# A change to a kernel

A Trainium2 kernel in Tile for eight cores. Each change is traced through the code before it is run; then its result is given, and at the end why.

## The inputs

From the reference program:

~~~python
kernel_name = 'mk_vit_tower_cls_d1_tok_img1024_r4_01a92c'
~~~

The reference program's inputs, by name, type and shape, before any split over the cores:

~~~text
x: bfloat16 [16, 96, 96, 3]
cls_tok: bfloat16 [1, 1, 256]
L0_tok_W_proj: bfloat16 [256, 768]
L0_tok_b_proj: bfloat16 [256]
L0_tok_pos_emb: bfloat16 [36, 256]
L0_attn_Wq: bfloat16 [256, 256]
L0_attn_Wk: bfloat16 [256, 256]
L0_attn_Wv: bfloat16 [256, 256]
L0_attn_Wo: bfloat16 [256, 256]
L0_attn_bo: bfloat16 [256]
L0_attn_betas: bfloat16 [1, 4, 1, 1]
L0_attn_mem: bfloat16 [4, 64, 64]
L0_attn_z: bfloat16 [4, 64, 1]
L0_ffn_ln_gamma: bfloat16 [256]
L0_ffn_ln_beta: bfloat16 [256]
L0_ffn_router_w: bfloat16 [8, 256]
L0_ffn_w12: bfloat16 [8, 2048, 256]
L0_ffn_w3: bfloat16 [8, 256, 1024]
~~~

## The kernel

This version passes the check below.

~~~python
from concourse import mybir
F32 = mybir.dt.float32
BF = mybir.dt.bfloat16
F32R = mybir.dt.float32r
ET = mybir.EngineType
ALU = mybir.AluOpType
ACTF = mybir.ActivationFunctionType
AX = mybir.AxisListType
T = 74
TP = 80
NR = 8
D = 256
CAP = 185
CW = 186
ST = (93, 92)
S0 = (0, 93)
NEG = -1.0e30
EPS = 1e-5
def input_shard_spec():
    e = ("core_a", "core_b", "hbm")
    return {
        "x": (e, None, None, None),
        "L0_ffn_w12": (e, None, None),
        "L0_ffn_w3": (e, None, None),
    }
def kernel(tc, ins, outs):
    nc = tc.nc
    V, A, P, G, SP = nc.vector, nc.scalar, nc.tensor, nc.gpsimd, nc.sync
    out = outs[0][:, :, :]
    ins = {k: v[tuple(slice(None) for _ in v.shape)] for k, v in ins.items()}
    with tc.sbuf_pool(name="const", bufs=1) as cp, tc.psum_pool(name="ptr", bufs=2) as ptr, \
            tc.psum_pool(name="pf", bufs=5) as pf, \
            tc.psum_pool(name="pw", bufs=1) as pwm, \
            tc.manual_schedule(engines={ET.PE, ET.Activation, ET.DVE}):
        def sb(shape, dt, name):
            return cp.tile(shape, dt, name=name)
        def pst(cols):
            return ptr.tile([128, cols], F32, name="tr")
        def psf(cols):
            return pf.tile([128, cols], F32, name="f")
        def pairs(ap):
            return ap.bitcast(F32)
        def asel(t_ap, pattern, op, fill, base, cm):
            G.affine_select(out=t_ap, in_=t_ap, pattern=pattern, compare_op=op, fill=fill, base=base,
                            channel_multiplier=cm)
        x = ins["x"]
        wp = sb([128, 2, 768], BF, "wp")
        wpv = ins["L0_tok_W_proj"].rearrange("(o p) d -> p o d", p=128)
        xp = sb([72, 768], BF, "xp")
        def xload(eng, j):
            eng.dma_start(out=xp[12 * j:12 * j + 12, :].rearrange("p (a f) -> p a f", a=16),
                          in_=x[:, :, 16 * j:16 * j + 16, :].rearrange("b (i a) q c -> (b i) a (q c)", a=16))
        def wload(key, name, pat="(o p) d -> p o d"):
            t = sb([128, 2, D], BF, name)
            SP.dma_start(out=t[:], in_=ins[key].rearrange(pat, **({"j": 2} if "j" in pat else {"p": 128})))
            return t
        zer = sb([128, 512], BF, "zer")
        idf = sb([128, 128], F32, "idf")
        idb = sb([128, 128], BF, "idb")
        amat = sb([128, D], BF, "amat")
        st1 = sb([T, 9], F32, "st1")
        st2 = sb([T, 9], F32, "st2")
        pt = [sb([128, 2, 37], F32, "pt%d" % c) for c in range(3)]
        sel = sb([128, 2, 37], BF, "sel")
        mw = sb([T, 452], BF, "mw")
        mask = mw[:, 0:4 * T].rearrange("p (h k) -> p h k", h=4)
        maskT = sb([T, 4, T], BF, "maskT")
        qz = sb([128, 2, 2, T], F32R, "qz")
        rz = sb([128, 2, T], F32, "rz")
        rb = sb([128, T], F32, "rb")
        nid = sb([T, T], F32, "nid")
        onf = sb([128, 128], F32, "onf")
        mzf = sb([128, 2, 130], F32, "mzf")
        mt = sb([128, 2, 64], BF, "mt")
        zt = sb([128, 2], BF, "zt")
        bom = sb([128, D + 16], BF, "bom")
        hbx = sb([T, 16], F32, "hbx")
        selb = sb([128, T], BF, "selb")
        vx = sb([T, 4, 66], F32R, "vx")
        tri = sb([128, 128], BF, "tri")
        trj = sb([128, 128], BF, "trj")
        iota = sb([128, CW], BF, "iota")
        rI = sb([128, 5, 129], BF, "rI")
        xf = sb([TP, D], BF, "xf")
        msk = sb([TP, 8], BF, "msk")
        wgt = sb([TP, 8], BF, "wgt")
        A.preload_act_table_set("natural_log_exp_and_others")
        V.memset(zer[:], 0.0)
        V.memset(idf[:], 0.0)
        V.memset(amat[:], 0.0)
        V.memset(sel[:], 0.0)
        V.memset(mw[:], 0.0)
        V.memset(maskT[:], 0.0)
        for c in range(3):
            V.memset(pt[c][:], 0.0)
        V.memset(bom[:], 0.0)
        V.memset(st1[:], 0.0)
        V.memset(st1[:, 8:9], D * EPS)
        V.memset(st2[:], 0.0)
        V.memset(st2[:, 8:9], D * EPS * EPS / (1.0 + EPS))
        V.memset(onf[:], 1.0 / D)
        V.memset(selb[:], 0.0)
        V.memset(selb[0:1, :], 1.0)
        V.memset(vx[:].bitcast(F32), 1.0)
        V.memset(rz[:], 0.0)
        V.memset(mzf[:], 0.0)
        V.memset(tri[:], 1.0)
        V.memset(trj[:], 1.0)
        V.memset(xf[:], 0.0)
        V.memset(msk[:], 0.0)
        V.memset(wgt[:], 0.0)
        gbb = [sb([128, 2], BF, "gbb%d" % i) for i in range(3)]
        betab = sb([128, 4], BF, "betab")
        with tc.manual_schedule(engines={ET.Pool, ET.SP}):
            xload(G, 4)
            xload(G, 5)
            asel(idf[:], [[-1, 128]], ALU.not_equal, 1.0, 0, 1)
            asel(sel[0:37], [[0, 2], [-1, 37]], ALU.not_equal, 1.0, 0, 1)
            asel(mask, [[0, 4], [-1, T]], ALU.is_ge, NEG, 0, 1)
            asel(sel[0:38], [[0, 2], [-1, 37]], ALU.is_ge, 1.0, 37000, -1000)
            asel(mask[:, :, 0:37], [[0, 4], [0, 37]], ALU.is_ge, NEG, 36, -1)
            asel(maskT[:], [[0, 4], [1, T]], ALU.is_ge, NEG, 0, -1)
            asel(maskT[:, :, 37:T], [[0, 4], [0, 37]], ALU.is_ge, NEG, -37, 1)
            for i, k in enumerate(("L0_ffn_ln_gamma", "L0_ffn_ln_beta", "L0_attn_bo")):
                G.dma_start(out=gbb[i][:], in_=ins[k].rearrange("(p j) -> p j", j=2))
            SP.dma_start(out=wp[:], in_=wpv)
            for j in range(4):
                xload(SP, j)
            SP.dma_start(out=amat[1:37, :], in_=ins["L0_tok_pos_emb"])
            SP.dma_start(out=amat[0:1, :], in_=ins["cls_tok"].rearrange("a b d -> (a b) d"))
            SP.dma_start(out=amat[37:38, :], in_=ins["L0_tok_b_proj"].unsqueeze(0))
            wq = wload("L0_attn_Wq", "wq")
            wk = wload("L0_attn_Wk", "wk")
            rw = sb([NR, D], BF, "rw")
            SP.dma_start(out=rw[:], in_=ins["L0_ffn_router_w"])
            wv = wload("L0_attn_Wv", "wv")
            wo = wload("L0_attn_Wo", "wo", "(p j) d -> p j d")
            mem = ins["L0_attn_mem"].rearrange("(c q) d e -> q d c e", q=2)
            for q in range(2):
                SP.dma_start(out=mt[64 * q:64 * q + 64], in_=mem[q])
            SP.dma_start(out=zt[:], in_=ins["L0_attn_z"].rearrange("(c q) d o -> (q d) (c o)", q=2))
            SP.dma_start(out=bom[0:1, 0:D], in_=ins["L0_attn_bo"].unsqueeze(0))
            SP.dma_start(out=betab[:], in_=ins["L0_attn_betas"].rearrange("a h b c -> (a h b c)").partition_broadcast(128))
            w12 = sb([128, 2, 8, D], BF, "w12")
            w12v = ins["L0_ffn_w12"].rearrange("e (u p o) d -> p (e u) o d", u=2, p=128)
            for u in range(2):
                SP.dma_start(out=w12[:, u], in_=w12v[:, u])
            w3 = sb([128, 2, 1024], BF, "w3")
            SP.dma_start(out=w3[:], in_=ins["L0_ffn_w3"].rearrange("e (o p) f -> p (e o) f", p=128))
            gcf = sb([128, 2, 2], F32, "gcf")
            asel(tri[:], [[1, 128]], ALU.is_gt, 0.0, 0, -1)
            asel(trj[:], [[1, 128]], ALU.is_ge, 0.0, 0, -1)
            G.iota(iota[:], [[1, CW]], base=0, channel_multiplier=0, allow_small_or_imprecise_dtypes=True)
            G.memset(iota[:, CAP:CW], -5.0)
            for i in range(2):
                G.tensor_copy(out=gcf[:, i, :], in_=gbb[i][:])
            G.tensor_copy(out=rI[:, :, 0:128], in_=idf[:].unsqueeze(1).to_broadcast([128, 5, 128]))
            for q in range(2):
                rows = slice(64 * q, 64 * q + 64)
                G.tensor_copy(out=mzf[rows, :, 64 * q:64 * q + 64], in_=mt[rows])
                G.tensor_copy(out=mzf[rows, :, 128 + q:129 + q], in_=zt[rows].unsqueeze(2))
        V.tensor_copy(out=idb[:], in_=idf[:])
        V.tensor_scalar(out=nid[:], in0=idf[0:T, 0:T], scalar1=-1.0, scalar2=None, op0=ALU.mult)
        idr = sb([T, T], F32R, "idr")
        G.tensor_copy(out=idr[:], in_=idf[0:T, 0:T])
        ge = sb([128, 8], F32, "ge")
        wm = pwm.tile([128, 512], F32, name="wm")
        def warm(n, cols=256):
            for _ in range(n):
                P.matmul(wm[:, 0:cols], lhsT=zer[:, 0:128], rhs=zer[:, 0:cols], start=True, stop=True)
        wpt = [sb([128, D], F32, "wpt%d" % c) for c in range(3)]
        pse = [pst(512), pst(512), psf(512)]
        hp = psf(512)
        P.matmul(hp[0:T, 0:D + 16], lhsT=zer[:, 0:T], rhs=zer[:, 0:D + 16], start=True, stop=False)
        warm(2 * 5)
        for c in range(3):
            for o in range(2):
                P.transpose(out=pse[c][:, o * 128:(o + 1) * 128], in_=pairs(wp[:, o, :])[:, c * 128:(c + 1) * 128], identity=idf[:])
            (A.copy if c else V.tensor_copy)(out=wpt[c][:], in_=pse[c][:, 0:256])
        xps = [psf(512), psf(512), psf(512)]
        for c in range(3):
            P.transpose(out=xps[c][:, 0:72], in_=pairs(xp[:])[:, c * 128:(c + 1) * 128], identity=idf[0:72, 0:72])
        for c in range(3):
            V.tensor_copy(out=pt[c][:, :, 1:37].rearrange("p b (i j) -> p b i j", j=6),
                          in_=xps[c][:, 0:72].rearrange("p (j b i) -> p b i j", j=6, b=2))
        sc = psf(512)
        P.matmul(sc[:, 0:452], lhsT=idb[0:T, :], rhs=mw[:], start=True, stop=True)
        lts = [pt[c][:].rearrange("p b n -> p (b n)").bitcast(BF).rearrange("p (n j) -> p n j", j=2) for c in range(3)]
        rts = [wpt[c][:].bitcast(BF).rearrange("p (n j) -> p n j", j=2) for c in range(3)]
        for c in range(3):
            lt, rt = lts[c], rts[c]
            for j in range(2):
                P.matmul(hp[0:T, 0:D], lhsT=lt[:, :, j], rhs=rt[:, :, j], start=False, stop=False)
        P.matmul(hp[0:T, 0:D], lhsT=sel[:].rearrange("p b n -> p (b n)"), rhs=amat[:], start=False, stop=True)
        def wT(name, extra=0):
            t = sb([128, D + extra], F32, name)
            return t, t[:].bitcast(BF).rearrange("p (n j) -> p n j", j=2)
        wqt, wqb = wT("wqt")
        wkt, wkb = wT("wkt")
        wvt, wvb = wT("wvt", 16)
        def wtr(src):
            ps = pst(512)
            for o in range(2):
                P.transpose(out=ps[:, o * 128:(o + 1) * 128], in_=pairs(src[:, o, :]), identity=idf[:])
            return ps
        mv1 = sb([T, 2], F32, "mv1")
        lv1 = sb([T, 1], F32, "lv1")
        r1 = sb([T, 1], F32, "r1")
        rwt = sb([128, 2, 8], BF, "rwt")
        rwg = sb([128, 2, 8], F32, "rwg")
        rwc = sb([128, 2, 8], F32, "rwc")
        V.bn_stats(out=st1[:, 0:6], in_=hp[0:T, 0:D])
        V.bn_aggr(out=mv1[:], in_=st1[:])
        for jd in range(2):
            hT1 = sc[:, 300 + jd * T:300 + (jd + 1) * T]
            for c in range(3):
                for j in range(2):
                    P.matmul(hT1, lhsT=rts[c][:, jd::2, j], rhs=lts[c][:, :, j], start=False, stop=False, skip_group_check=True)
            P.matmul(hT1, lhsT=amat[:, jd::2], rhs=sel[:].rearrange("p b n -> p (b n)"), start=False, stop=False, skip_group_check=True)
        pq = wtr(wq)
        prw = wm[:, 256:512]
        for j in range(2):
            P.matmul(prw[:, j * 8:j * 8 + 8], lhsT=rw[:, j::2], rhs=idb[0:8, 0:8], start=True, stop=True)
        P.matmul(sc[:, 300:300 + 2 * T], lhsT=mv1[:, 0:1].to_broadcast([T, 128]), rhs=nid[:].unsqueeze(1).to_broadcast([T, 2, T]),
                 start=False, stop=True, skip_group_check=True)
        pk = wtr(wk)
        V.tensor_copy(out=wqt[:], in_=pq[:, 0:D])
        A.activation(out=lv1[:], in_=mv1[:, 1:2], func=ACTF.Ln)
        A.activation(out=r1[:], in_=lv1[:], func=ACTF.Exp, scale=-0.5)
        xh = sb([128, 2, T], BF, "xh")
        xl = sb([128, 2, T], BF, "xl")
        xpsv = sc[:, 300:300 + 2 * T].rearrange("p (j n) -> p j n", j=2)
        V.tensor_copy(out=xh[:], in_=xpsv)
        rp = wm[:, 384:384 + T]
        P.matmul(rp, lhsT=r1[:].to_broadcast([T, 128]), rhs=idf[0:T, 0:T], start=True, stop=True)
        A.copy(out=wkt[:], in_=pk[:, 0:D])
        A.copy(out=rb[:], in_=rp)
        V.tensor_tensor(out=xl[:], in0=xpsv, in1=xh[:], op=ALU.subtract)
        for q in range(2):
            V.tensor_copy(out=rz[64 * q:64 * q + 64, q, :], in_=rb[64 * q:64 * q + 64])
        V.tensor_copy(out=rwt[:], in_=prw[:, 0:16].rearrange("p (j n) -> p j n", j=2))
        V.tensor_tensor(out=rwg[:], in0=rwt[:], in1=gbb[0][:].unsqueeze(2).to_broadcast([128, 2, 8]), op=ALU.mult)
        wox = sb([128, 2, D + 16], F32R, "wox")
        sT = psf(512)
        qp = psf(512)
        kp = psf(512)
        for w, dst in ((wqb, qp), (wkb, kp)):
            for i, xx in enumerate((xh, xl)):
                for c in range(2):
                    for j in range(2):
                        P.matmul(dst[:, c * T:(c + 1) * T], lhsT=w[:, c * 128:(c + 1) * 128, j], rhs=xx[:, j, :],
                                 start=(i == 0 and c == 0 and j == 0), stop=(i == 1 and c == 1 and j == 1))
        pm = prw[:, 16:24]
        for j in range(2):
            P.matmul(pm, lhsT=onf[:], rhs=rwg[:, j, :], start=(j == 0), stop=(j == 1))
        P.matmul(sT[0:T, 0:4 * T], lhsT=idb[0:T, 0:T], rhs=maskT[:].rearrange("p h k -> p (h k)"), start=True, stop=False)
        pv = wtr(wv)
        A.copy(out=wvt[:, 0:D], in_=pv[:, 0:D])
        kT = sb([128, 2, T], F32R, "kT")
        eq = sb([128, 2, T], F32, "eq")
        qs = sb([128, 2, T], F32, "qs")
        qpv = qp[:, 0:2 * T].rearrange("p (c n) -> p c n", c=2)
        V.tensor_tensor(out=qz[:], in0=qpv.unsqueeze(1).to_broadcast([128, 2, 2, T]), in1=rz[:].unsqueeze(2).to_broadcast([128, 2, 2, T]), op=ALU.mult)
        V.tensor_tensor(out=kT[:], in0=kp[:, 0:2 * T].rearrange("p (c n) -> p c n", c=2), in1=rb[:].unsqueeze(1).to_broadcast([128, 2, T]), op=ALU.mult)
        V.tensor_tensor(out=qs[:], in0=qpv, in1=rb[:].unsqueeze(1).to_broadcast([128, 2, T]), op=ALU.mult)
        V.tensor_tensor(out=rwc[:], in0=rwg[:], in1=pm.unsqueeze(1).to_broadcast([128, 2, 8]), op=ALU.subtract)
        rhv = [wvb[:, D + 8 * t:D + 8 * t + 8, :].rearrange("p n j -> p j n") for t in range(2)]
        G.tensor_copy(out=rhv[0], in_=rwc[:])
        G.tensor_tensor(out=rhv[1], in0=rwc[:], in1=rhv[0], op=ALU.subtract)
        A.activation(out=eq[:], in_=qs[:], func=ACTF.Exp)
        A.activation(out=ge[:, 0:4], in_=betab[:], func=ACTF.Exp, scale=-1.0)
        A.activation(out=ge[:, 4:8], in_=betab[:], func=ACTF.Exp, scale=1.0)
        for h in (0, 2, 1, 3):
            P.matmul(sc[0:T, h * T:(h + 1) * T], lhsT=qz[:, h % 2, h // 2, :], rhs=kT[:, h // 2, :], start=False, stop=True, skip_group_check=True)
        for h in (0, 2, 1, 3):
            P.matmul(sT[0:T, h * T:(h + 1) * T], lhsT=kT[:, h // 2, :], rhs=qz[:, h % 2, h // 2, :], start=False, stop=False)
        G.tensor_scalar(out=ge[:], in0=ge[:], scalar1=1.0, scalar2=1.0e30, op0=ALU.add, op1=ALU.min)
        G.tensor_copy(out=vx[:, :, 64:65], in_=ge[0:T, 4:8].unsqueeze(2))
        nm = sb([T, 4], BF, "nm")
        sq = sb([128, 2, T], F32, "sq")
        V.tensor_reduce(out=nm[:], in_=sc[0:T, 0:4 * T].rearrange("p (h k) -> p h k", h=4), axis=AX.X, op=ALU.max, negate=True)
        V.tensor_scalar(out=eq[:], in0=eq[:], scalar1=1.0, scalar2=None, op0=ALU.min)
        V.scalar_tensor_tensor(out=sq[:], in0=qs[:], scalar=0.0, in1=eq[:], op0=ALU.max, op1=ALU.add)
        vp = psf(512)
        for n, (xx, j) in enumerate(((xh, 0), (xh, 1), (xl, 0), (xl, 1))):
            P.matmul(vp[0:T, 0:D], lhsT=xx[:, j, :], rhs=wvb[:, 0:D, j], start=(n == 0), stop=(n == 3))
        for h in range(4):
            P.matmul(sT[0:T, h * T:(h + 1) * T], lhsT=nm[:, h:h + 1].to_broadcast([T, T]), rhs=idb[0:T, 0:T], start=False, stop=(h == 3))
        pw = pst(512)
        pwv = pw[:].rearrange("p (c n j) -> p c n j", c=2, j=2)
        for c in range(2):
            for j in range(2):
                P.matmul(pwv[:, c, :, j], lhsT=wo[:, j, c * 128:(c + 1) * 128], rhs=idb[:], start=True, stop=True)
        pT = sb([T, 4, T], F32R, "pT")
        A.activation(out=pT[:], in_=sT[0:T, 0:4 * T].rearrange("p (h k) -> p h k", h=4), func=ACTF.Exp)
        V.tensor_scalar(out=vx[:, :, 0:64], in0=vp[0:T, 0:D].rearrange("p (h e) -> p h e", h=4), scalar1=r1[:], scalar2=None, op0=ALU.mult)
        A.copy(out=wox[:, :, 0:D], in_=pw[:].rearrange("p (c n) -> p c n", c=2))
        am = [psf(512), pst(512)]
        zv = sc[0:T, 448:452].rearrange("p (c q) -> p c q", c=2)
        for c in range(2):
            P.matmul(zv[:, c, :], lhsT=sq[:, c, :], rhs=mzf[:, c, 128:130], start=True, stop=True)
        P.matmul(am[0][0:T, 0:128], lhsT=sq[:, 0, :], rhs=mzf[:, 0, 0:128], start=True, stop=True)
        av = psf(512)
        avv = av[0:T, 0:264].rearrange("p (h e) -> p h e", h=4)
        for h in range(4):
            P.matmul(avv[:, h, :], lhsT=pT[:, h, :], rhs=vx[:, h, :], start=True, stop=True)
        for n, (xx, j) in enumerate(((xh, 0), (xh, 1), (xl, 0), (xl, 1))):
            P.matmul(vp[0:T, D:D + 16], lhsT=xx[:, j, :], rhs=wvb[:, D:D + 16, j], start=(n == 0), stop=(n == 3))
        pmt = prw[:, 64:96]
        for c in range(2):
            for j in range(2):
                P.matmul(pmt[:, c * 16:c * 16 + 16], lhsT=wo[:, j, c * 128:(c + 1) * 128], rhs=wvb[:, D:D + 16, j], start=(j == 0), stop=(j == 1))
        P.matmul(am[1][0:T, 0:128], lhsT=sq[:, 1, :], rhs=mzf[:, 1, 0:128], start=True, stop=True)
        pc = prw[0:T, 32:40]
        for j in range(2):
            P.matmul(pc, lhsT=gbb[1][:, j:j + 1].to_broadcast([128, T]), rhs=rwt[:, j, :], start=(j == 0), stop=(j == 1))
        cbc = sb([T, 8], F32, "cbc")
        mts = sb([128, 2, 8], F32, "mts")
        den = sb([T, 2, 2], F32, "den")
        oa = [sb([T, 128], F32R, "oa%d" % c) for c in range(2)]
        V.scalar_tensor_tensor(out=den[:], in0=zv, scalar=1e-6, in1=ge[0:T, 0:4].rearrange("p (c q) -> p c q", c=2),
                               op0=ALU.add, op1=ALU.mult)
        V.reciprocal(out=den[:], in_=den[:])
        for c in range(2):
            for q in range(2):
                A.activation(out=oa[c][:, 64 * q:64 * q + 64], in_=am[c][0:T, 64 * q:64 * q + 64], func=ACTF.Copy, scale=den[:, c, q:q + 1])
        w12t = [[sb([128, 4, 128], F32, "w12t%d%d" % (u, g)) for g in range(2)] for u in range(2)]
        def f12(u, g, late=0):
            ps = pst(512)
            def tr(o):
                P.transpose(out=ps[:, o * 128:(o + 1) * 128], in_=pairs(w12[:, u, 4 * g + o, :]), identity=idf[:])
            for o in range(4 - late):
                tr(o)
            def ev(eng):
                eng(out=w12t[u][g][:].rearrange("p o n -> p (o n)"), in_=ps[:])
            return (ev, tr) if late else ev
        w12b = [[w12t[u][g][:].bitcast(BF).rearrange("p o (n j) -> p o n j", j=2) for g in range(2)] for u in range(2)]
        w3t = [sb([128, 2, D], F32, "w3t%d" % g) for g in range(2)]
        w3v = [pairs(w3[:, o, :]).rearrange("p (n q) -> p q n", q=4) for o in range(2)]
        def f3(g):
            ps = (pst if g else psf)(512)
            for c in range(2):
                for o in range(2):
                    P.transpose(out=ps[:, c * 256 + o * 128:c * 256 + (o + 1) * 128], in_=w3v[o][:, 2 * g + c, :], identity=idf[:])
            def ev(eng, cs=slice(0, 2)):
                eng(out=w3t[g][:, cs, :], in_=ps[:].rearrange("p (c n) -> p c n", c=2)[:, cs, :])
            return ev
        w3b = [w3t[g][:].bitcast(BF).rearrange("p c (n j) -> p c n j", j=2) for g in range(2)]
        rs = sb([T, 4], F32, "rs")
        oq = sb([T, 4, 64], F32R, "oq")
        V.reciprocal(out=rs[:], in_=avv[:, :, 64])
        V.tensor_reduce(out=mts[:], in_=pmt.rearrange("p (c t n) -> p c n t", c=2, t=2), axis=AX.X, op=ALU.add)
        G.tensor_copy(out=wox[:, :, D:D + 8], in_=mts[:])
        G.tensor_tensor(out=wox[:, :, D + 8:D + 16], in0=mts[:], in1=wox[:, :, D:D + 8].bitcast(F32), op=ALU.subtract)
        V.tensor_tensor(out=oq[:], in0=avv[:, :, 0:64], in1=rs[:].unsqueeze(2).to_broadcast([T, 4, 64]), op=ALU.mult)
        V.tensor_copy(out=cbc[:], in_=pc)
        V.tensor_copy(out=hbx[:], in_=vp[0:T, D:D + 16])
        h2 = hp
        e0, tr0 = f12(0, 0, 1)
        ot = psf(512)
        oT = sb([128, 2, T], F32R, "oT")
        oqf = oq[:].rearrange("p h e -> p (h e)")
        for n, (src, c) in enumerate(((oa[0][:], 0), (oqf[:, 0:128], 0), (oqf[:, 128:256], 1), (oa[1][:], 1))):
            P.matmul(ot[:, c * T:(c + 1) * T], lhsT=src, rhs=idr[:], start=(n == 0), stop=(n == 3))
        tr0(3)
        A.copy(out=oT[:], in_=ot[:, 0:2 * T].rearrange("p (c n) -> p c n", c=2))
        for j in range(2):
            P.matmul(h2[0:T, D:D + 16], lhsT=gbb[2][:, j:j + 1].to_broadcast([128, T]), rhs=wvb[:, D:D + 16, j], start=False, stop=True, skip_group_check=True)
        P.matmul(h2[0:T, 0:D + 16], lhsT=selb[:], rhs=bom[:], start=False, stop=True, skip_group_check=True)
        P.matmul(h2[0:T, D:D + 16], lhsT=idf[0:T, 0:T], rhs=hbx[:], start=False, stop=True, skip_group_check=True)
        e0(A.copy)
        for c in range(2):
            P.matmul(h2[0:T, 0:D + 16], lhsT=oT[:, c, :], rhs=wox[:, c, :], start=False, stop=True, skip_group_check=True)
        e1 = f12(1, 0)
        e2 = f12(0, 1)
        mv2 = sb([T, 2], F32, "mv2")
        lv2 = sb([T, 1], F32, "lv2")
        r2 = sb([T, 1], F32, "r2")
        nmr = sb([T, 1], F32, "nmr")
        lr = sb([T, 8], F32, "lr")
        lg = sb([T, 8], F32, "lg")
        m8 = sb([T, 8], F32, "m8")
        V.bn_stats(out=st2[:, 0:6], in_=h2[0:T, 0:D])
        V.bn_aggr(out=mv2[:], in_=st2[:])
        A.activation(out=lv2[:], in_=mv2[:, 1:2], func=ACTF.Ln, scale=1.0 + EPS)
        A.activation(out=r2[:], in_=lv2[:], func=ACTF.Exp, scale=-0.5)
        e2(A.copy)
        V.tensor_reduce(out=lr[:], in_=h2[0:T, D:D + 16].rearrange("p (t n) -> p n t", t=2), axis=AX.X, op=ALU.add)
        e1(V.tensor_copy)
        V.scalar_tensor_tensor(out=lg[:], in0=lr[:], scalar=r2[:], in1=cbc[:, 0:8], op0=ALU.mult, op1=ALU.add)
        V.tensor_scalar(out=nmr[:], in0=mv2[:, 0:1], scalar1=r2[:], scalar2=-1.0, op0=ALU.mult, op1=ALU.mult)
        V.tensor_scalar(out=lg[:], in0=lg[:], scalar1=1.0e4, scalar2=-1.0e4, op0=ALU.min, op1=ALU.max)
        A.activation(out=xf[0:T, :], in_=h2[0:T, 0:D], func=ACTF.Identity, scale=r2[:], bias=nmr[:])
        V.max(out=m8[:], in_=lg[:])
        V.tensor_scalar(out=msk[0:T, :], in0=lg[:], scalar1=m8[:, 1:2], scalar2=None, op0=ALU.is_ge)
        dl = sb([T, 8], F32, "dl")
        ex = sb([T, 8], F32, "ex")
        me = sb([T, 8], F32, "me")
        ssum = sb([T, 1], F32, "ssum")
        V.tensor_scalar(out=dl[:], in0=lg[:], scalar1=m8[:, 0:1], scalar2=None, op0=ALU.subtract)
        A.activation(out=ex[:], in_=dl[:], func=ACTF.Exp)
        A.preload_act_table(ACTF.Silu)
        V.scalar_tensor_tensor(out=me[:], in0=lg[:], scalar=m8[:, 1:2], in1=ex[:], op0=ALU.is_ge, op1=ALU.mult, accum_out=ssum[:])
        V.tensor_scalar(out=ssum[:], in0=ssum[:], scalar1=1e-12, scalar2=None, op0=ALU.add)
        xall = sb([128, 5, D], BF, "xall")
        rall = sb([128, 5], BF, "rall")
        wall = sb([128, 5], BF, "wall")
        con = [sb([128, NR, T], BF, "con%d" % h) for h in range(2)]
        rcv = [sb([128, NR, T], BF, "rcv%d" % h) for h in range(2)]
        fin = [sb([T, 128], BF, "fin%d" % h) for h in range(2)]
        fall = sb([T, NR, D], BF, "fall")
        with tc.collective(replica_groups=[list(range(8))],
                           shared_outs=[xall[:], rall[:], wall[:], rcv[0][:], rcv[1][:], fall[:]], sems=7) as cc:
            s0, s1, s2, s3, s4, s5, s6 = cc.sems
            cc.remote_dma_broadcast_einops(rall[:], msk[:], remote_sem=s1, rearrange="R (p c) S -> S (R p) c", sizes={"c": 5})
            cc.remote_dma_broadcast_einops(xall[:], xf[:], remote_sem=s0, repeat="R (p c) f -> S (R p) c f", sizes={"c": 5})
            V.reciprocal(out=ssum[:], in_=ssum[:])
            V.tensor_scalar(out=wgt[0:T, :], in0=me[:], scalar1=ssum[:], scalar2=None, op0=ALU.mult)
            cc.remote_dma_broadcast_einops(wall[:], wgt[:], remote_sem=s5, rearrange="R (p c) S -> S (R p) c", sizes={"c": 5})
            e3 = f12(1, 1)
            e5 = f3(1)
            warm(2, 256)
            e3(A.copy)
            e5(A.copy)
            cc.wait_inc(s1, 16, acquire=[rall[:]])
            pp = psf(512)
            for c in range(4, -1, -1):
                P.matmul(pp[:, 0:c + 1], lhsT=tri[:], rhs=rall[:, c:c + 1].to_broadcast([128, c + 1]), start=(c == 4), stop=False)
                if c < 4:
                    P.matmul(pp[:, c + 1:5], lhsT=trj[:], rhs=rall[:, c:c + 1].to_broadcast([128, 4 - c]), start=False, stop=(c == 0))
            posm = sb([128, 5], F32, "posm")
            S = [sb([128, CW], BF, "S%d" % r) for r in range(5)]
            V.scalar_tensor_tensor(out=posm[:], in0=rall[:], scalar=-1000.0, in1=pp[:, 0:5], op0=ALU.mult, op1=ALU.add)
            xg = [psf(512), psf(512)]
            e4 = f3(0)
            warm(0, 128)
            for r in range(5):
                V.tensor_scalar(out=S[r][:], in0=iota[:], scalar1=posm[:, r:r + 1], scalar2=1000.0, op0=ALU.subtract, op1=ALU.is_equal)
                if r == 0:
                    cc.wait_inc(s0, 16, acquire=[xall[:]])
                    cc.wait_inc(s5, 16, acquire=[wall[:]])
                for j in range(2):
                    P.matmul(xg[j][:, 0:CW], lhsT=xall[:, r, j::2], rhs=S[r][:], start=(r == 0), stop=(r == 4))
            G.tensor_copy(out=rI[:, :, 128:129], in_=wall[:].unsqueeze(2))
            xgs = sb([128, 2, CW], BF, "xgs")
            V.tensor_scalar(out=xgs[:, 0, :], in0=xg[0][:, 0:CW], scalar1=gcf[:, 0, 0:1], scalar2=gcf[:, 1, 0:1], op0=ALU.mult, op1=ALU.add)
            A.activation(out=xgs[:, 1, :], in_=xg[1][:, 0:CW], func=ACTF.Identity, scale=gcf[:, 0, 1:2], bias=gcf[:, 1, 1:2])
            hT = [sb([128, 2, CW], BF, "hT%d" % c) for c in range(4)]
            sg = [sb([128, 2, CW], F32, "sg%d" % c) for c in range(4)]
            PT = [sb([ST[s], NR, TP], BF, "PT%d" % s) for s in range(2)]
            def gu(c):
                gp, up = psf(512), (psf, pst, pst, psf)[c](512)
                for dst, u in ((gp, 0), (up, 1)):
                    for k in range(2):
                        for j in range(2):
                            o = 2 * c + k
                            P.matmul(dst[:, k * CW:(k + 1) * CW], lhsT=w12b[u][o // 4][:, o % 4, :, j], rhs=xgs[:, j, :], start=(j == 0), stop=(j == 1))
                A.activation(out=sg[c][:].rearrange("p k n -> p (k n)"), in_=gp[:, 0:2 * CW], func=ACTF.Silu)
                V.tensor_tensor(out=hT[c][:].rearrange("p k n -> p (k n)"), in0=up[:, 0:2 * CW],
                                in1=sg[c][:].rearrange("p k n -> p (k n)"), op=ALU.mult)
            wp8 = [sb([ST[s], 5], F32, "wp8%d" % s) for s in range(2)]
            ws = [sb([ST[s], 1], F32, "ws%d" % s) for s in range(2)]
            def ptt(s, g):
                pb = wm if s and g else (psf if s else pst)(512)
                c0, m = 3 * g, 3 - g
                pv = pb[0:ST[s], 0:129 * m].rearrange("p (c n) -> p c n", c=m)
                for c in range(m):
                    P.matmul(pv[:, c, :], lhsT=S[c0 + c][:, S0[s]:S0[s] + ST[s]], rhs=rI[:, c0 + c, :], start=True, stop=True)
                cpy = A.copy if s else V.tensor_copy
                cpy(out=PT[s][:].rearrange("p r (n c) -> p c r n", c=5)[:, c0:c0 + m],
                    in_=pv[:, :, 0:128].rearrange("p c (r n) -> p c r n", r=NR))
                cpy(out=wp8[s][:, c0:c0 + m].unsqueeze(2), in_=pv[:, :, 128:129])
            for s in range(2):
                for g in range(2):
                    ptt(s, g)
            gu(0)
            e4(A.copy, slice(0, 1))
            gu(1)
            e4(A.copy, slice(1, 2))
            gu(2)
            gu(3)
            h2s = sb([T, D], F32, "h2s")
            A.copy(out=h2s[:], in_=h2[0:T, 0:D])
            for s in range(2):
                V.tensor_reduce(out=ws[s][:], in_=wp8[s][:], axis=AX.X, op=ALU.add)
            ysb = [[sb([ST[s], 128], BF, "ysb%d%d" % (h, s)) for s in range(2)] for h in range(2)]
            yp = [[psf(512), psf(512)] for h in range(2)]
            ny = [[0, 0], [0, 0]]
            def ymm(h, s, c):
                for k in range(2):
                    P.matmul(yp[h][s][0:ST[s], 0:128], lhsT=hT[c][:, k, S0[s]:S0[s] + ST[s]], rhs=w3b[c // 2][:, c % 2, h * 128:h * 128 + 128, k],
                             start=(ny[h][s] == 0), stop=(ny[h][s] == 7))
                    ny[h][s] += 1
            for c in range(3):
                for s in range(2):
                    ymm(0, s, c)
            ymm(1, 0, 0)
            ymm(1, 1, 0)
            ymm(0, 0, 3)
            ymm(0, 1, 3)
            for c in range(1, 4):
                for s in range(2):
                    ymm(1, s, c)
            for h in range(2):
                for s in range(2):
                    if s:
                        A.activation(out=ysb[h][s][:], in_=yp[h][s][0:ST[s], 0:128], func=ACTF.Copy, scale=ws[s][:])
                    else:
                        V.tensor_scalar(out=ysb[h][s][:], in0=yp[h][s][0:ST[s], 0:128], scalar1=ws[s][:], scalar2=None, op0=ALU.mult)
            for h in range(2):
                ops = [pst(512), pst(512)] if h else [psf(512), wm]
                for g in range(2):
                    for s in range(2):
                        P.matmul(ops[g][:, 0:4 * T], lhsT=ysb[h][s][:], rhs=PT[s][:, 4 * g:4 * g + 4, 0:T], start=(s == 0), stop=(s == 1))
                    (A.copy if g else V.tensor_copy)(out=con[h][:, 4 * g:4 * g + 4, :].rearrange("p r n -> p (r n)"), in_=ops[g][:, 0:4 * T])
            for h in range(2):
                cc.remote_dma_broadcast_einops(rcv[h][:], con[h][:], remote_sem=(s2, s3)[h], rearrange="R p S n -> S p R n")
            warm(4, 256)
            for h in range(2):
                fp = psf(512)
                cc.wait_inc((s2, s3)[h], 16, acquire=[rcv[h][:]])
                for r in range(NR):
                    P.matmul(fp[0:T, 0:128], lhsT=rcv[h][:, r, :], rhs=idb[:], start=(r == 0), stop=(r == NR - 1))
                V.tensor_tensor(out=fin[h][:], in0=fp[0:T, 0:128], in1=h2s[:, h * 128:(h + 1) * 128], op=ALU.add)
                cc.remote_dma_broadcast_einops(fall[:, :, h * 128:(h + 1) * 128], fin[h][:], remote_sem=(s4, s6)[h], repeat="R p f -> S p R f")
            cc.wait_inc(s4, 16, acquire=[fall[:]])
            cc.wait_inc(s6, 16, acquire=[fall[:]])
        SP.dma_start(out=out.rearrange("b t d -> (b t) d").rearrange("(r p) d -> p r d", p=T), in_=fall[:])
~~~

## The check

Each version is built for the chip and then run in the instruction-level simulator with its race detector on. The run must end, and the outputs must be finite and agree with the reference within bounds. A version can fail by a data race, a semaphore race, a deadlock, NaN or inf, wrong values, a read of memory that it has not written, or a refusal by the build. The simulator fills memory that was never written with NaN and refuses most reads of bytes that still belong to an earlier tile. Tile gives a tile its slot at its first write; tiles of one tag take their slots in the order in which the code first writes them, while other ready work may be reordered; a deadlock over slots is found when the kernel is built.

## Change 1, to the kernel above

~~~diff
--- before.py
+++ after.py
@@ -183,8 +183,6 @@
         for c in range(3):
             V.tensor_copy(out=pt[c][:, :, 1:37].rearrange("p b (i j) -> p b i j", j=6),
                           in_=xps[c][:, 0:72].rearrange("p (j b i) -> p b i j", j=6, b=2))
-        sc = psf(512)
-        P.matmul(sc[:, 0:452], lhsT=idb[0:T, :], rhs=mw[:], start=True, stop=True)
         lts = [pt[c][:].rearrange("p b n -> p (b n)").bitcast(BF).rearrange("p (n j) -> p n j", j=2) for c in range(3)]
         rts = [wpt[c][:].bitcast(BF).rearrange("p (n j) -> p n j", j=2) for c in range(3)]
         for c in range(3):
@@ -211,6 +209,8 @@
         rwc = sb([128, 2, 8], F32, "rwc")
         V.bn_stats(out=st1[:, 0:6], in_=hp[0:T, 0:D])
         V.bn_aggr(out=mv1[:], in_=st1[:])
+        sc = psf(512)
+        P.matmul(sc[:, 0:452], lhsT=idb[0:T, :], rhs=mw[:], start=True, stop=True)
         for jd in range(2):
             hT1 = sc[:, 300 + jd * T:300 + (jd + 1) * T]
             for c in range(3):
@@ -223,23 +223,21 @@
             P.matmul(prw[:, j * 8:j * 8 + 8], lhsT=rw[:, j::2], rhs=idb[0:8, 0:8], start=True, stop=True)
         P.matmul(sc[:, 300:300 + 2 * T], lhsT=mv1[:, 0:1].to_broadcast([T, 128]), rhs=nid[:].unsqueeze(1).to_broadcast([T, 2, T]),
                  start=False, stop=True, skip_group_check=True)
-        pk = wtr(wk)
         V.tensor_copy(out=wqt[:], in_=pq[:, 0:D])
         A.activation(out=lv1[:], in_=mv1[:, 1:2], func=ACTF.Ln)
         A.activation(out=r1[:], in_=lv1[:], func=ACTF.Exp, scale=-0.5)
+        rp = wm[:, 384:384 + T]
+        P.matmul(rp, lhsT=r1[:].to_broadcast([T, 128]), rhs=idf[0:T, 0:T], start=True, stop=True)
+        pk = wtr(wk)
         xh = sb([128, 2, T], BF, "xh")
         xl = sb([128, 2, T], BF, "xl")
         xpsv = sc[:, 300:300 + 2 * T].rearrange("p (j n) -> p j n", j=2)
-        V.tensor_copy(out=xh[:], in_=xpsv)
-        rp = wm[:, 384:384 + T]
-        P.matmul(rp, lhsT=r1[:].to_broadcast([T, 128]), rhs=idf[0:T, 0:T], start=True, stop=True)
+        A.copy(out=xh[:], in_=xpsv)
+        A.copy(out=rb[:], in_=rp)
         A.copy(out=wkt[:], in_=pk[:, 0:D])
-        A.copy(out=rb[:], in_=rp)
         V.tensor_tensor(out=xl[:], in0=xpsv, in1=xh[:], op=ALU.subtract)
         for q in range(2):
             V.tensor_copy(out=rz[64 * q:64 * q + 64, q, :], in_=rb[64 * q:64 * q + 64])
-        V.tensor_copy(out=rwt[:], in_=prw[:, 0:16].rearrange("p (j n) -> p j n", j=2))
-        V.tensor_tensor(out=rwg[:], in0=rwt[:], in1=gbb[0][:].unsqueeze(2).to_broadcast([128, 2, 8]), op=ALU.mult)
         wox = sb([128, 2, D + 16], F32R, "wox")
         sT = psf(512)
         qp = psf(512)
@@ -250,12 +248,10 @@
                     for j in range(2):
                         P.matmul(dst[:, c * T:(c + 1) * T], lhsT=w[:, c * 128:(c + 1) * 128, j], rhs=xx[:, j, :],
                                  start=(i == 0 and c == 0 and j == 0), stop=(i == 1 and c == 1 and j == 1))
-        pm = prw[:, 16:24]
-        for j in range(2):
-            P.matmul(pm, lhsT=onf[:], rhs=rwg[:, j, :], start=(j == 0), stop=(j == 1))
         P.matmul(sT[0:T, 0:4 * T], lhsT=idb[0:T, 0:T], rhs=maskT[:].rearrange("p h k -> p (h k)"), start=True, stop=False)
         pv = wtr(wv)
         A.copy(out=wvt[:, 0:D], in_=pv[:, 0:D])
+        pm = prw[:, 16:24]
         kT = sb([128, 2, T], F32R, "kT")
         eq = sb([128, 2, T], F32, "eq")
         qs = sb([128, 2, T], F32, "qs")
@@ -263,10 +259,8 @@
         V.tensor_tensor(out=qz[:], in0=qpv.unsqueeze(1).to_broadcast([128, 2, 2, T]), in1=rz[:].unsqueeze(2).to_broadcast([128, 2, 2, T]), op=ALU.mult)
         V.tensor_tensor(out=kT[:], in0=kp[:, 0:2 * T].rearrange("p (c n) -> p c n", c=2), in1=rb[:].unsqueeze(1).to_broadcast([128, 2, T]), op=ALU.mult)
         V.tensor_tensor(out=qs[:], in0=qpv, in1=rb[:].unsqueeze(1).to_broadcast([128, 2, T]), op=ALU.mult)
-        V.tensor_tensor(out=rwc[:], in0=rwg[:], in1=pm.unsqueeze(1).to_broadcast([128, 2, 8]), op=ALU.subtract)
-        rhv = [wvb[:, D + 8 * t:D + 8 * t + 8, :].rearrange("p n j -> p j n") for t in range(2)]
-        G.tensor_copy(out=rhv[0], in_=rwc[:])
-        G.tensor_tensor(out=rhv[1], in0=rwc[:], in1=rhv[0], op=ALU.subtract)
+        V.tensor_copy(out=rwt[:], in_=prw[:, 0:16].rearrange("p (j n) -> p j n", j=2))
+        V.tensor_tensor(out=rwg[:], in0=rwt[:], in1=gbb[0][:].unsqueeze(2).to_broadcast([128, 2, 8]), op=ALU.mult)
         A.activation(out=eq[:], in_=qs[:], func=ACTF.Exp)
         A.activation(out=ge[:, 0:4], in_=betab[:], func=ACTF.Exp, scale=-1.0)
         A.activation(out=ge[:, 4:8], in_=betab[:], func=ACTF.Exp, scale=1.0)
@@ -279,11 +273,17 @@
         nm = sb([T, 4], BF, "nm")
         sq = sb([128, 2, T], F32, "sq")
         V.tensor_reduce(out=nm[:], in_=sc[0:T, 0:4 * T].rearrange("p (h k) -> p h k", h=4), axis=AX.X, op=ALU.max, negate=True)
+        V.tensor_tensor(out=rwc[:], in0=rwg[:], in1=pm.unsqueeze(1).to_broadcast([128, 2, 8]), op=ALU.subtract)
+        rhv = [wvb[:, D + 8 * t:D + 8 * t + 8, :].rearrange("p n j -> p j n") for t in range(2)]
+        G.tensor_copy(out=rhv[0], in_=rwc[:])
+        G.tensor_tensor(out=rhv[1], in0=rwc[:], in1=rhv[0], op=ALU.subtract)
         V.tensor_scalar(out=eq[:], in0=eq[:], scalar1=1.0, scalar2=None, op0=ALU.min)
         V.scalar_tensor_tensor(out=sq[:], in0=qs[:], scalar=0.0, in1=eq[:], op0=ALU.max, op1=ALU.add)
         vp = psf(512)
         for n, (xx, j) in enumerate(((xh, 0), (xh, 1), (xl, 0), (xl, 1))):
             P.matmul(vp[0:T, 0:D], lhsT=xx[:, j, :], rhs=wvb[:, 0:D, j], start=(n == 0), stop=(n == 3))
+        for j in range(2):
+            P.matmul(pm, lhsT=onf[:], rhs=rwg[:, j, :], start=(j == 0), stop=(j == 1))
         for h in range(4):
             P.matmul(sT[0:T, h * T:(h + 1) * T], lhsT=nm[:, h:h + 1].to_broadcast([T, T]), rhs=idb[0:T, 0:T], start=False, stop=(h == 3))
         pw = pst(512)
~~~

### Trace

1. Hunks in order.
   - H1/H2: `sc = psf(512)` and its mask matmul move from before `lts` to after `V.bn_aggr(out=mv1...)` (tag "f", bufs 5).
   - H3: `pk = wtr(wk)` moves below the `rp` matmul; `xh` is now copied by ScalarE; `rb` is copied before `wkt`; `rwt` and `rwg` leave this place.
   - H4: the two `pm` matmuls leave; the name `pm = prw[:, 16:24]` stays, after `wvt`.
   - H5: `rwc` and the two `rhv` copies leave; `rwt` and `rwg` arrive after `qs`.
   - H6: `rwc` and `rhv` arrive after the `nm` reduce; the `pm` matmuls arrive after the `vp` matmuls.

2. Slots of tag "f". First writes before `sc`: `pse[2]`, `hp`, `xps[0..2]`, which is five. `sc` is the sixth and needs one back. `pse[2]` is freed by `A.copy` into `wpt[2]`; the `xps` tiles by the VectorE copies into `pt`. All are issued earlier and wait for nothing from `sc`. Then `sT`, `qp` and `kp` take the other three freed slots beside `hp` and `sc`. `vp` needs `qp` or `kp` back: their last readers `qz`, `kT`, `qs` stand ahead of `vp` in the code and need only `rz`, `rb` and the projections. No cycle here.

3. Does the late mask matmul still precede its accumulators? `P.matmul(sc[:, 0:452], ..., start=True, stop=True)` stands before the `hT1` loop, whose matmuls use `start=False`. Columns 300 to 447 receive zeros from `mw` and set their bits first; the mean matmul with `nid` comes later. TensorE writes land in issue order per the Trainium skill's PSUM page, so the sum is intact.

4. Does moving `rp` ahead of `pk` block anything? PE waits for `r1`, from ScalarE Ln and Exp, from `mv1`, from `hp`. None needs `pk`. `pk` is the fourth tag "tr" tile, with two slots; the older ones are evacuated by copies already queued. `wkt` is queued on ScalarE after `xh` and `rb`, and these need `sc` and `rp`, both issued before `pk`. This closes.

5. `A.copy(out=xh[:], in_=xpsv)` is a ScalarE read of fp32 PSUM with a bf16 SBUF output, which is legal. `xl` still subtracts `xh` afterwards on VectorE, a cross-engine dependency Tile orders. `rz` reads `rb` after its copy.

6. `rwt` and `rwg`: written after `qs`, from `prw[:, 0:16]`, that is `wm` columns 256 to 271, written by the two `rw` matmuls. The intervening `rp` write is at 384 to 457 and leaves that data alone (`first_mm` clears bits, not data). `rwg` is written before the `pm` matmuls that read it.

7. Who writes `pm` before `rwc` reads it? The code now has, in order: `V.tensor_tensor(out=rwc[:], in0=rwg[:], in1=pm...)`, then `rhv[0]`, `rhv[1]`, then the `vp` matmuls, then `P.matmul(pm, lhsT=onf[:], rhs=rwg[:, j, :], ...)`. In the version before, the matmuls came first. Tile derives dependencies from trace order, so the later matmul is a write after a read: it waits for `rwc`, and `rwc` waits for no `pm` matmul.

8. Could an earlier write cover those bytes? `pm` is `wm` columns 272 to 279.
   - `warm(2 * 5)` uses `cols=256`: columns 0 to 255.
   - The `rw` matmuls, j = 0 and 1: columns 256 to 263 and 264 to 271.
   - `rp`: 384 to 457.
   - `pmt` at 320 to 351, `pc` at 288 to 295 and the later `wm` users all come afterwards.
   
   Pool "pw" has bufs=1 and only this tile so far. Hence columns 272 to 279 have no writer before `rwc`. The simulator has NaN there.

9. Could this be a race or deadlock instead? The pair is ordered as read then write, so it is no race. `rwc` needs `rwg` and has no wait on `pm`'s producer; PE then waits on VectorE, which does not wait on it. The tile already has its slot since `warm`, so the slot rule gives no objection at build.

10. Consequence: `rwc` takes unwritten values in all 16 columns, `rhv` carries them into `wvt` columns 256 to 271, and through `pmt` and `vp[:, D:D+16]` to the router logits. The first event is the read itself, certain on every schedule.

11. Weighing: all other moves close. The certain fault is `rwc` reading `pm` ahead of its only writer. It should surface as a read of never-written PSUM; the same fault could be reported as NaN on the way, which ranks second.

Verdict before the run: it reads memory that it has not written, or goes out of bounds (chance of passing: 3 in 100).

### Result

The version read memory that it had not written, or went out of bounds.

~~~text
concourse.bass_interp.WorkerFailure: Worker process crashed during simulation: 1 (exit code 1), 2 (exit code 1), 3 (exit code 1), 4 (exit code 1), 5 (exit code 1), 6 (exit code 1), 7 (exit code 1), 8 (exit code 1)
Worker 1 raised RuntimeError: Attempt to read data for psum tensor wm_245 (id: 1) accessed memory that's uninitialized
(The other workers' errors are in this exception's `raised`, and on stderr.)
~~~

## Trying a fix

Steps 7 and 8 found it: `wm_245` is the `wm` tile, and the uninitialized bytes are `pm`, columns 272 to 279, read by `rwc` before the `onf` matmuls. The repair puts those matmuls between `rwg` and `rwc`; the other moved lines stay.

~~~diff
--- before.py
+++ after.py
@@ -274,4 +274,6 @@
         sq = sb([128, 2, T], F32, "sq")
         V.tensor_reduce(out=nm[:], in_=sc[0:T, 0:4 * T].rearrange("p (h k) -> p h k", h=4), axis=AX.X, op=ALU.max, negate=True)
+        for j in range(2):
+            P.matmul(pm, lhsT=onf[:], rhs=rwg[:, j, :], start=(j == 0), stop=(j == 1))
         V.tensor_tensor(out=rwc[:], in0=rwg[:], in1=pm.unsqueeze(1).to_broadcast([128, 2, 8]), op=ALU.subtract)
         rhv = [wvb[:, D + 8 * t:D + 8 * t + 8, :].rearrange("p n j -> p j n") for t in range(2)]
@@ -283,6 +285,4 @@
         for n, (xx, j) in enumerate(((xh, 0), (xh, 1), (xl, 0), (xl, 1))):
             P.matmul(vp[0:T, 0:D], lhsT=xx[:, j, :], rhs=wvb[:, 0:D, j], start=(n == 0), stop=(n == 3))
-        for j in range(2):
-            P.matmul(pm, lhsT=onf[:], rhs=rwg[:, j, :], start=(j == 0), stop=(j == 1))
         for h in range(4):
             P.matmul(sT[0:T, h * T:(h + 1) * T], lhsT=nm[:, h:h + 1].to_broadcast([T, T]), rhs=idb[0:T, 0:T], start=False, stop=(h == 3))
~~~

PE now writes `pm` after the score matmuls, and `rwg` stands earlier on VectorE, so the matmuls wait on nothing behind them and `rwc` then reads both summed products. The count of tiles and slots is unchanged. `start=True` clears bits of the `wm` bank, but no accumulation group is open there. The remaining risk is a second fault among the other moves, which the first one hid; their orders and slots recount cleanly. Chance of passing: 94 in 100.

The patched version passed the check.

The pass confirms that with the `pm` matmuls ahead of `rwc` nothing else stops this version, though no moved hunk was tested alone and the patched version was not run on a chip. It cures the fault, since the mean is computed before it is subtracted. It gives up the place of the `pm` matmuls behind `vp`. Moving `rwc` and both `rhv` writes directly below them there would be another mend.

## Why change 1 failed

The rule comes from the code's order: a dependency follows the order in which accesses are traced, so a writer placed later waits for the reader and cannot feed it. Before the change, both `pm` matmuls were issued ahead of `rwc`, which protected the subtraction.

On a chip the values would be wrong too (not run): the PSUM page says data persist from earlier kernels, or read 0.0 first in a fresh process, so `rwc` would subtract something other than the mean and reach the router logits.

The trace in hindsight. The forecast before the first run was right. Steps 7 and 8 decided it: the reversed order of `rwc` and its producer, and the column count that leaves the slice without an earlier writer.

The result settles the doubt left in step 11, unwritten read or NaN first: the simulator refused the read. Step 9's exclusion of a build deadlock agrees with it, as the run got as far as simulation. The patched version passed with the moves cleared in steps 2 to 6 still in place, so the check found no second fault behind the first.

To carry over. When a change moves a producer and its consumer separately, find in the new order the write that fills each slice before its first read, counting columns of a shared PSUM tile, because Tile makes a later writer wait for the read instead of feeding it.
